# A change to a kernel

A Trainium2 kernel in raw Bass. Each change is traced through the code before it is run; then its result is given, and at the end why.

## The inputs

From the reference program:

~~~python
kernel_name = 'mk_xattn_ffn_d1_seqx_r4_8e2e26'
~~~

The reference program's inputs, by name, type and shape:

~~~text
x: float32 [4, 512, 256]
ctx_768: float32 [4, 512, 192]
L0_xattn_Wq: float32 [256, 256]
L0_xattn_bq: float32 [256]
L0_xattn_Wk: float32 [192, 256]
L0_xattn_bk: float32 [256]
L0_xattn_Wv: float32 [192, 256]
L0_xattn_bv: float32 [256]
L0_ffn_Wr: float32 [8, 256]
L0_ffn_W1: float32 [8, 1024, 256]
L0_ffn_b1: float32 [8, 1024]
L0_ffn_W2: float32 [8, 256, 1024]
L0_ffn_b2: float32 [8, 256]
~~~

## The kernel

This version passes the check below. Parts that the changes do not touch are left out, as marked.

~~~python
from contextlib import ExitStack
import concourse.bass as bass
from concourse import mybir
F32 = mybir.dt.float32
F16 = mybir.dt.float16
BF16 = mybir.dt.bfloat16
I32 = mybir.dt.int32
ALU = mybir.AluOpType
ACT = mybir.ActivationFunctionType
AX = mybir.AxisListType
P = 128
B, LQ, D = 4, 512, 256
LK, TXT = 512, 192
E, M = 8, 1024
EPS = 1e-5
SCALE = float(D) ** -0.5
QT = LQ // P
KT = LK // P
NT = B * QT
DC = D // P
MC = M // P
TXT2 = TXT - P
N = NT * P
ROW = D + 4
TR = P
REGION = TR + N
TILES = (2 * N + E * (TR - 1)) // TR
UNITS = 2 * E
RING = 3
XR = 4
HALVES = 2
MH = MC // HALVES
def projection_order():
    def steps(name, b, count):
        return [(name, b, k) for k in range(count)]
    order = steps("k", 0, DC) + steps("v", 0, KT) + steps("xt", 0, DC) + steps("q", 0, DC)
    for b in range(B):
        u = QT * b
        if b:
            order += steps("sum", u - 1, 1) + steps("x2t", b - 1, DC) + steps("logits", b - 1, 1)
        order += steps("sum", u, 1)
        if b + 1 < B:
            order += steps("k", b + 1, DC) + steps("sum", u + 1, 1) + steps("xt", b + 1, DC)
            order += steps("v", b + 1, KT) + steps("sum", u + 2, 1) + steps("q", b + 1, DC)
        if b:
            order += steps("rank", b - 1, 1)
    order += steps("sum", UNITS - 3, 1) + steps("x2t", B - 1, DC) + steps("sum", UNITS - 2, 1)
    order += steps("logits", B - 1, 1) + steps("rank", B - 1, 1) + steps("sum", UNITS - 1, 1)
    return {use: n for n, use in enumerate(order)}
def taken_by_vector(use, n):
    return use[0] == "rank" or (use[0] in ("v", "q") and n % 2 == 1)
def build(nc, x, ctxT, Wq, bq, Wk, bk, Wv, bv, WrT, W1T, b1, W2T, b2, rows, out):
    uses = projection_order()
    with ExitStack() as ctx:
        def psum(name, shape, dt=F32):
            return ctx.enter_context(nc.psum_tensor(name, shape, dt))
        def sem(name):
            return ctx.enter_context(nc.semaphore(name))
        def sb(name, shape, dt=F32, scope=ctx):
            return scope.enter_context(nc.sbuf_tensor(name, shape, dt))
        w1h = sb("w1h", [P, E, DC * M], F16)
        w1l = sb("w1l", [P, E, DC * M], F16)
        w2h = sb("w2h", [P, E, MC * D], F16)
        w2l = sb("w2l", [P, E, MC * D], F16)
        ident = sb("ident", [P, P])
        before = sb("before", [P, P], BF16)
        ones = sb("ones", [P, P], BF16)
        ones32 = sb("ones32", [P, P])
        half = sb("half", [P, NT])
# ... lines 70 to 72 left out
        b1_sb = sb("b1_sb", [P, E, MC])
# ... lines 74 to 82 left out
        down = sb("down", [P, UNITS, 2], I32)
# ... lines 84 to 87 left out
        expert_of = sb("expert_of", [P, TILES], I32)
# ... lines 89 to 93 left out
        def sa(name, shape, dt=F32):
            return sb(name, shape, dt, attn)
# ... lines 96 to 135 left out
        flat_q = qT[:].rearrange("p c n -> p (c n)")
        tile_expert = flat_q[:, 0:2 * TILES * E].rearrange("p (k t e) -> p k t e", k=2, e=E)
        by_expert = flat_k[:, 0:4 * E].rearrange("p (k e) -> p k e", e=E)
        by_tile = flat_k[:, 4 * E:4 * E + 7 * TILES].rearrange("p (k t) -> p k t", t=TILES)
        below = flat_k[:, LK:LK + E * (N // TR)].rearrange("p (e t) -> p e t", t=N // TR)
        attn.close()
        moe = ExitStack()
        def sm(name, shape, dt=F32):
            return sb(name, shape, dt, moe)
        g = sm("g", [P, 2, MC, TR])
        b2_sb = sm("b2_sb", [P, E, D])
        xt = sm("xt", [P, XR, ROW])
        xh = sm("xh", [P, 2, DC, TR], F16)
        xl = sm("xl", [P, 2, DC, TR], F16)
        gh = sm("gh", [P, 2, MC, TR], F16)
        gl = sm("gl", [P, 2, MC, TR], F16)
        y1 = sm("y1", [P, 2, D])
        y2 = sm("y2", [P, 2, D])
        gates = sm("gates", [P, 2, 3])
        moe.close()
        proj = [psum(f"proj{i}", [P, 512]) for i in range(2)]
        s_ps = [psum(f"s_ps{i}", [P, 512]) for i in range(2)]
        t_ps = [psum(f"t_ps{i}", [P, 512]) for i in range(2)]
        o_ps = [psum(f"o_ps{i}", [P, 512]) for i in range(2)]
        h_ps = [s_ps[0], s_ps[1], t_ps[0], t_ps[1]]
        y_ps = o_ps
        xT_ps = proj
        wk_in = sem("wk_in")
        w_in = sem("w_in")
# ... lines 165 to 211 left out
        turned = sem("turned")
        xs_ready = sem("xs_ready")
        h_full = sem("h_full")
        g_ready = sem("g_ready")
        gs_ready = sem("gs_ready")
        y_full = sem("y_full")
        y_ready = sem("y_ready")
        xs_high = sem("xs_high")
        g_high = sem("g_high")
        y_biased = sem("y_biased")
        marked = sem("marked")
        warmed = sem("warmed")
        def bank_of(*use):
            return proj[uses[use] % 2]
        def unit_tiles(u):
            e = u // 2
            return (w1h[:, e, :], w1l[:, e, :]) if u % 2 == 0 else (w2h[:, e, :], w2l[:, e, :])
        def rows_landed(t, slot):
            return t * (16 // XR) + (16 - slot * (16 // XR))
        block = ctx.enter_context(nc.Block())
        @block.sync
        def _(sp):
            def load_unit(u):
                if u >= RING:
                    sp.wait_ge(low_ready, u - RING + 1)
                src = W1T[u // 2] if u % 2 == 0 else W2T[u // 2]
                c = DC if u % 2 == 0 else MC
                sp.dma_start(staged[:, u % RING, :].rearrange("p (c n) -> p c n", c=c),
                             src.rearrange("(c p) n -> p c n", p=P)).then_inc(staged_in[u % RING], 16)
            def load_ctx(b):
                if b:
                    sp.wait_ge(proj_full, uses["v", b - 1, KT - 1] + 1)
                sp.dma_start(ctx_sb[:, 0, :], ctxT[b, 0:P, :]).then_inc(ctx_in, 16)
                sp.dma_start(ctx_sb[0:TXT2, 1, :], ctxT[b, P:TXT, :]).then_inc(ctx_in, 16)
            sp.dma_start(wk_sb[:, 0, :], Wk[0:P, :]).then_inc(wk_in, 16)
            sp.dma_start(wk_sb[0:TXT2, 1, :], Wk[P:TXT, :]).then_inc(wk_in, 16)
            load_ctx(0)
            sp.dma_start(x_sb[:, 0, :, :], x[0].rearrange("(t p) d -> p t d", p=P)).then_inc(x_in[0], 16)
            sp.dma_start(wv_sb[:, 0, :], Wv[0:P, :]).then_inc(w_in, 16)
            sp.dma_start(wv_sb[0:TXT2, 1, :], Wv[P:TXT, :]).then_inc(w_in, 16)
            sp.dma_start(wq_sb[:], Wq.rearrange("(c p) n -> p c n", p=P)).then_inc(w_in, 16)
            sp.dma_start(x_sb[:, 1, :, :], x[1].rearrange("(t p) d -> p t d", p=P)).then_inc(x_in[1], 16)
            sp.dma_start(wr_sb[:], WrT.rearrange("(c p) n -> p c n", p=P)).then_inc(wr_in, 16)
            for u in range(RING):
                load_unit(u)
            load_ctx(1)
            for u in range(RING, UNITS):
                if u % QT == 1 and u // QT + 1 < B:
                    load_ctx(u // QT + 1)
                load_unit(u)
            sp.wait_ge(tables_ready, 1)
            for i in range(2):
                sp.wait_ge(sent[i], 16 * NT)
            sp.wait_ge(stored, 16 * B)
            sp.wait_ge(low_ready, UNITS - 1)
            def load_rows(t, slot):
                if not isinstance(t, int) or t >= XR:
                    sp.wait_ge(added, t * 16 - (XR - 1) * 16)
                first = sp.value_load(row_of[0:1, bass.ds(t, 1)], min_val=0, max_val=E * REGION - TR)
                sp.dma_start(xt[:, slot, :], rows[bass.ds(first, TR), :]).then_inc(xt_in[slot], 16)
            for t in range(XR - 1):
                load_rows(t, t)
            sp.dma_start(b2_sb[:], b2.partition_broadcast(P)).then_inc(b2_in, 16)
            load_rows(XR - 1, XR - 1)
            with sp.Fori(XR, XR * (TILES // XR), XR) as t:
                for k in range(XR):
                    load_rows(t + k, k)
            for t in range(XR * (TILES // XR), TILES):
                load_rows(t, t % XR)
            sp.wait_ge(spare_set, 16)
            sp.wait_ge(added, 16 * TILES)
        @block.gpsimd
        def _(pool):
            nc.gpsimd.memset(ident[:], 0.0).then_inc(prep, 1)
            nc.gpsimd.memset(ones[:], 1.0).then_inc(prep, 1)
            nc.gpsimd.memset(send[0][:], 0.0).then_inc(prep, 1)
            nc.gpsimd.memset(ones32[:], 1.0)
            nc.gpsimd.memset(half[:], -0.5)
            nc.gpsimd.memset(none[:], 0.0)
            nc.gpsimd.memset(sq[:], 0.0)
            nc.gpsimd.memset(warm[:], 0.0)
            pool.wait_ge(prep, 3)
            nc.gpsimd.affine_select(out=ident[:], in_=ident[:], compare_op=ALU.not_equal, fill=1.0, base=0,
                                    pattern=[[-1, P]], channel_multiplier=1)
# ... lines 296 to 304 left out
            nc.gpsimd.iota(send[0][:, 0, D + 3:D + 4].bitcast(I32), pattern=[[0, 1]], base=N, channel_multiplier=1)
            nc.gpsimd.iota(base[:], pattern=[[REGION, E]], base=TR, channel_multiplier=0, **exact).then_inc(consts, 1)
            pool.wait_ge(consts, 1)
            for e in range(E):
                pool.dma_start(rows[e * REGION:e * REGION + TR, :], send[0][:, 0, :]).then_inc(zeros_set, 16)
            pool.dma_start(out[N:N + TR, :], send[0][:, 0, 0:D]).then_inc(spare_set, 16)
            pool.wait_ge(b_in, 48)
            pool.wait_ge(consts, 1)
            def rsqrt(which, b, var, done):
                pool.wait_ge(var, b + 1)
                nc.gpsimd.tensor_tensor(rstd[:, which, b * QT:(b + 1) * QT], vare[:, which, b * QT:(b + 1) * QT],
                                        half[:, b * QT:(b + 1) * QT], ALU.pow).then_inc(done, 1)
            def add_bv(b):
                pool.wait_ge(xn_ready, b + 1)
                for q in range(QT):
                    nc.gpsimd.tensor_tensor(x_sb[:, b % 2, q, :], x_sb[:, b % 2, q, :], bv_sb[:], ALU.add).then_inc(bv_added, 1)
            def send_rows(b, k):
                pool.wait_ge(gate_ready, b + 1)
                for q in range(QT):
                    pool.indirect_dma_start(out=rows, out_offset=bass.IndirectOffsetOnAxis(ap=place[:, b, k, q:q + 1], axis=0),
                                            in_=send[b % 2][:, q, :], in_offset=None).then_inc(sent[b % 2], 16)
            rsqrt(0, 0, ln_var, ln_rstd)
            add_bv(0)
# ... lines 328 to 338 left out
            for b in range(B - 2, B):
                send_rows(b, 0)
                send_rows(b, 1)
            pool.wait_ge(stored, 16 * B)
            pool.wait_ge(spare_set, 16)
            def scatter(t, slot):
                if not isinstance(t, int) or t:
                    pool.wait_ge(added, t * 16)
                pool.wait_ge(y_ready, t + 1)
                pool.sem_inc(scattering, 1)
                pool.indirect_dma_start(out=out, out_offset=bass.IndirectOffsetOnAxis(ap=xt[:, slot, D + 3:D + 4].bitcast(I32), axis=0),
                                        in_=y2[:, slot % 2, :], in_offset=None, compute_op=ALU.add).then_inc(added, 16)
            for t in range(3):
                scatter(t, t)
            with pool.Fori(3, TILES - 4, XR) as t:
                for k in range(XR):
                    scatter(t + k, (3 + k) % XR)
            for t in range(TILES - 4, TILES):
                scatter(t, t % XR)
        @block.tensor
        def _(pe):
            pe.wait_ge(wk_in, 32)
            def begin(use):
                n = uses[use]
                if n >= 2:
                    pe.wait_ge(proj_free[n % 2], n // 2)
                return proj[n % 2]
            def taken(use):
                pe.wait_ge(proj_free[uses[use] % 2], uses[use] // 2 + 1)
            part = [P, TXT2]
            def keys(b):
                pe.wait_ge(ctx_in, 32 * (b + 1))
                for c in range(DC):
                    bank = begin(("k", b, c))
                    for t in range(2):
                        i = nc.tensor.matmul(bank[:, 0:LK], wk_sb[0:part[t], t, c * P:(c + 1) * P],
                                             ctx_sb[0:part[t], t, :], start=(t == 0), stop=(t == 1))
                    i.then_inc(proj_full, 1)
            def values(b):
                for k in range(KT):
                    bank = begin(("v", b, k))
                    for t in range(2):
                        i = nc.tensor.matmul(bank[:, 0:D], ctx_sb[0:part[t], t, k * P:(k + 1) * P],
                                             wv_sb[0:part[t], t, :], start=(t == 0), stop=(t == 1))
                    i.then_inc(proj_full, 1)
            def turn_rows(name, b, src):
                for c in range(DC):
                    bank = begin((name, b, c))
                    for q in range(QT):
                        i = nc.tensor.transpose(bank[:, q * P:(q + 1) * P], src[:, q, c * P:(c + 1) * P], ident[:])
                    i.then_inc(proj_full, 1)
            def turn_x(b):
                pe.wait_ge(xn_ready, b + 1)
                turn_rows("xt", b, xn)
            def queries(b):
                taken(("xt", b, 0))
                taken(("xt", b, 1))
                for c in range(DC):
                    bank = begin(("q", b, c))
                    for t in range(DC):
                        i = nc.tensor.matmul(bank[:, 0:LQ], wq_sb[:, t, c * P:(c + 1) * P], normT[:, t, :],
                                             start=(t == 0), stop=(t == DC - 1))
                    i.then_inc(proj_full, 1)
            def scores(b, q):
                n = QT * b + q
                if q == 0:
                    taken(("q", b, 0))
                    taken(("q", b, 1))
                if n >= 2:
                    pe.wait_ge(p_ready, n - 1)
                for c in range(DC):
                    i = nc.tensor.matmul(s_ps[n % 2][:, 0:LK], qT[:, c, q * P:(q + 1) * P], kT[:, c, :],
                                         start=(c == 0), stop=(c == DC - 1))
                i.then_inc(s_full, 1)
            def turn_probs(b, q):
                n = QT * b + q
                pe.wait_ge(p_ready, n + 1)
                if n >= 2:
                    pe.wait_ge(pt_ready, n - 1)
                for k in range(KT):
                    i = nc.tensor.transpose(t_ps[n % 2][:, k * P:(k + 1) * P], probs[:, n % 2, k * P:(k + 1) * P], ident[:])
                i.then_inc(t_full, 1)
            def attend(b, q):
                n = QT * b + q
                pe.wait_ge(pt_ready, n + 1)
                if n >= 2:
                    pe.wait_ge(x2_ready, n - 1)
                for k in range(KT):
                    i = nc.tensor.matmul(o_ps[n % 2][:, 0:D], probsT[:, n % 2, k, :], v_sb[:, k, :],
                                         start=(k == 0), stop=(k == KT - 1))
                i.then_inc(o_full, 1)
            def turn_normal(b):
                pe.wait_ge(xn2_ready, b + 1)
                turn_rows("x2t", b, send[b % 2])
            def logits(b):
                bank = begin(("logits", b, 0))
                taken(("x2t", b, 0))
                taken(("x2t", b, 1))
                for q in range(QT):
                    for c in range(DC):
                        i = nc.tensor.matmul(bank[:, q * E:(q + 1) * E], normT[:, c, q * P:(q + 1) * P],
                                             wr_sb[:, c, :], start=(c == 0), stop=(c == DC - 1))
                i.then_inc(proj_full, 1)
            def ranks(b):
                bank = begin(("rank", b, 0))
                pe.wait_ge(chosen_ready, b + 1)
                m = chosen[:].rearrange("p q e -> p (q e)")
                n = QT * E
# ... lines 447 to 454 left out
            def add_all(u):
                pe.wait_ge(squared, u + 1)
                bank = begin(("sum", u, 0))
                nc.tensor.matmul(bank[:, 0:2], ones32[:], sq[:, u, :], start=True, stop=True).then_inc(proj_full, 1)
            keys(0)
            pe.wait_ge(w_in, 48)
            values(0)
            pe.wait_ge(consts, 1)
            turn_x(0)
            queries(0)
            pe.wait_ge(wr_in, 16)
            pe.wait_ge(b1q_ready, 1)
            for b in range(B):
                last = b == B - 1
# ... lines 469 to 501 left out
            turn_normal(B - 1)
            add_all(UNITS - 2)
            logits(B - 1)
            ranks(B - 1)
            add_all(UNITS - 1)
            pe.wait_ge(tables_ready, 1)
            def turn_tile(t, slot):
                pe.wait_ge(xt_in[slot], rows_landed(t, slot))
                for c in range(DC):
                    i = nc.tensor.transpose(xT_ps[slot % 2][:, c * TR:(c + 1) * TR],
                                            xt[:, slot, c * P:(c + 1) * P], ident[:])
                i.then_inc(turned, 1)
            def hidden(t, slot):
                e = pe.value_load(expert_of[0:1, bass.ds(t, 1)], min_val=0, max_val=E - 1)
                pe.wait_ge(xs_ready, t + 1)
                for m in range(MC):
                    bank = h_ps[slot % 2 * HALVES + m // MH]
                    k = 0
                    for w, r in ((w1h, xh), (w1h, xl), (w1l, xh)):
                        for c in range(DC):
                            at = c * M + m * P
                            i = nc.tensor.matmul(bank[:, (m % MH) * TR:(m % MH + 1) * TR],
                                                 w[:, bass.ds(e, 1), at:at + P].rearrange("p a n -> p (a n)"),
                                                 r[:, slot % 2, c, :], start=(k == 0), stop=(k == 3 * DC - 1))
                            k += 1
                    if m % MH == MH - 1:
                        i.then_inc(h_full, 1)
            def second(t, slot):
                e = pe.value_load(expert_of[0:1, bass.ds(t, 1)], min_val=0, max_val=E - 1)
                if not isinstance(t, int) or t >= 2:
                    pe.wait_ge(y_biased, t - 1)
                for m in range(MC):
                    if m % MH == 0:
                        pe.wait_ge(gs_ready, t * HALVES + (m // MH + 1))
                    for k, (l, w) in enumerate(((gh, w2h), (gh, w2l), (gl, w2h))):
                        i = nc.tensor.matmul(y_ps[slot % 2][:, 0:D], l[:, slot % 2, m, :],
                                             w[:, bass.ds(e, 1), m * D:(m + 1) * D].rearrange("p a n -> p (a n)"),
                                             start=(m == 0 and k == 0), stop=(m == MC - 1 and k == 2))
                i.then_inc(y_full, 1)
            def tile(t, phase, ahead):
                if ahead > 1:
                    turn_tile(t + 2, (phase + 2) % XR)
                if ahead > 0:
                    hidden(t + 1, (phase + 1) % XR)
                second(t, phase)
            turn_tile(0, 0)
            turn_tile(1, 1)
            pe.wait_ge(low_ready, UNITS)
            hidden(0, 0)
            for t in range(3):
                tile(t, t, 2)
            with pe.Fori(3, TILES - 4, XR) as t:
                for k in range(XR):
                    tile(t + k, (3 + k) % XR, 2)
            for t in range(TILES - 4, TILES):
                tile(t, t % XR, min(2, TILES - 1 - t))
        @block.scalar
        def _(act):
            act.dma_start(bk_sb[:], bk).then_inc(bk_in, 16)
            act.dma_start(bq_sb[:], bq).then_inc(b_in, 16)
            act.dma_start(b1_sb[:], b1).then_inc(b_in, 16)
            act.dma_start(bv_sb[:], bv.partition_broadcast(P)).then_inc(b_in, 16)
            act.wait_ge(bk_in, 16)
            def take(use, out_ap, in_ap, bias=None, scale=1.0):
                n = uses[use]
                if taken_by_vector(use, n):
                    return
                act.wait_ge(proj_full, n + 1)
                if bias is None:
                    nc.scalar.activation(out_ap, in_ap, ACT.Copy, scale=scale).then_inc(proj_free[n % 2], 1)
                else:
                    nc.scalar.activation(out_ap, in_ap, ACT.Identity, bias=bias, scale=scale).then_inc(proj_free[n % 2], 1)
            def soft(b, q):
                n = QT * b + q
                act.wait_ge(max_ready, n + 1)
                if n >= 2:
                    act.wait_ge(t_full, n - 1)
                nc.scalar.activation(probs[:, n % 2, :], s_ps[n % 2][:, 0:LK], ACT.Exp, bias=negmax[:, n:n + 1],
                                     accum_out=rowsum[:, n:n + 1]).then_inc(p_ready, 1)
            def take_turned(b, q):
                n = QT * b + q
                act.wait_ge(t_full, n + 1)
                if n >= 2:
                    act.wait_ge(o_full, n - 1)
                nc.scalar.activation(probsT[:, n % 2, :, :].rearrange("p a b -> p (a b)"), t_ps[n % 2][:],
                                     ACT.Copy).then_inc(pt_ready, 1)
            def square(u):
                act.wait_ge(staged_in[u % RING], 16 * (u // RING + 1))
                nc.scalar.activation(unit_tiles(u)[1].bitcast(BF16), staged[:, u % RING, :], ACT.Square,
                                     accum_out=sq[:, u, 0:1]).then_inc(squared, 1)
            def high(u):
                act.wait_ge(scale_ready, u + 1)
                nc.scalar.activation(unit_tiles(u)[0], staged[:, u % RING, :], ACT.Copy,
                                     scale=up[:, u, 0:1].bitcast(F32)).then_inc(high_ready, 1)
            def exps(b):
                act.wait_ge(lz_ready, b + 1)
                nc.scalar.activation(ez[:], less_top[:], ACT.Exp).then_inc(ez_ready, 1)
            def keys(b):
                for c in range(DC):
                    take(("k", b, c), kT[:, c, :], bank_of("k", b, c)[:, 0:LK], bias=bk_sb[:, c:c + 1])
            def values(b):
                for k in range(KT):
                    take(("v", b, k), v_sb[:, k, :], bank_of("v", b, k)[:, 0:D])
            def queries(b):
                for c in range(DC):
                    take(("q", b, c), qT[:, c, :], bank_of("q", b, c)[:, 0:LQ], bias=bqs_sb[:, c:c + 1], scale=SCALE)
            def turned_rows(name, b):
                for c in range(DC):
                    take((name, b, c), normT[:, c, :], bank_of(name, b, c)[:])
            def store(b):
                act.wait_ge(x2_ready, QT * (b + 1))
                if b:
                    act.wait_ge(stored, 16 * b)
                act.dma_start(out[b * LQ:(b + 1) * LQ, :].rearrange("(t p) d -> p t d", p=P),
                              x_sb[:, b % 2, :, :]).then_inc(stored, 16)
            def load_x(b):
                act.wait_ge(xn2_ready, b - 1)
                act.wait_ge(stored, 16 * (b - 1))
                act.dma_start(x_sb[:, b % 2, :, :], x[b].rearrange("(t p) d -> p t d", p=P)).then_inc(x_in[b % 2], 16)
            keys(0)
            values(0)
            turned_rows("xt", 0)
            act.wait_ge(bqs_ready, 1)
            queries(0)
            act.wait_ge(consts, 1)
            def take_logits(b):
                take(("logits", b, 0), lg[:].rearrange("p a b -> p (a b)"), bank_of("logits", b, 0)[:, 0:QT * E])
# ... lines 629 to 668 left out
            turned_rows("x2t", B - 1)
            square(UNITS - 2)
            take_logits(B - 1)
            exps(B - 1)
            high(UNITS - 2)
            square(UNITS - 1)
            high(UNITS - 1)
            def gelu_table():
                nc.scalar.activation(warm[:, 1:2], warm[:, 0:1], ACT.Gelu).then_inc(warmed, 1)
            gelu_table()
            act.wait_ge(warmed, 1)
            act.wait_ge(tables_ready, 1)
            def gelus(t, u):
                e = act.value_load(expert_of[0:1, bass.ds(t, 1)], min_val=0, max_val=E - 1)
                for s in range(HALVES):
                    act.wait_ge(h_full, t * HALVES + (s + 1))
                    for m in range(s * MH, (s + 1) * MH):
                        i = nc.scalar.activation(g[:, u, m, :], h_ps[u * HALVES + s][:, (m % MH) * TR:(m % MH + 1) * TR], ACT.Gelu,
                                                 bias=b1_sb[:, bass.ds(e, 1), m:m + 1].rearrange("p a n -> p (a n)"),
                                                 scale=down[:, bass.ds(e * 2, 1), 0:1].rearrange("p a n -> p (a n)").bitcast(F32))
                    i.then_inc(g_ready, 1)
            gelus(0, 0)
            with act.Fori(1, TILES - 1, 2) as t:
                gelu_table()
                gelus(t, 1)
                act.wait_ge(warmed, (t + 3) // 2)
                gelus(t + 1, 0)
        @block.vector
        def _(dve):
            links = [0]
            def link(ins):
                links[0] += 1
                ins.then_inc(chain, 1)
                dve.wait_ge(chain, links[0])
            def set_out():
                dve.wait_ge(b_in, 48)
                dve.wait_ge(consts, 1)
                nc.vector.tensor_scalar(bqs_sb[:], bq_sb[:], SCALE, None, ALU.mult).then_inc(bqs_ready, 1)
                link(nc.vector.tensor_tensor(b1q[:], b1_sb[:], b1_sb[:], ALU.mult))
                link(nc.vector.tensor_scalar(b1q[:], b1q[:], 4.0, None, ALU.mult))
                nc.vector.tensor_reduce(sq[:].rearrange("p (e k) c -> p e k c", k=2)[:, :, 0, 1], b1q[:], AX.X,
                                        ALU.add).then_inc(b1q_ready, 1)
                link(nc.vector.tensor_copy(nextrow[:, 0, :], base[:]))
            def take(use, out_ap, in_ap, *ops):
                n = uses[use]
                if not taken_by_vector(use, n):
                    return
                dve.wait_ge(proj_full, n + 1)
                if ops:
                    nc.vector.tensor_scalar(out_ap, in_ap, *ops).then_inc(proj_free[n % 2], 1)
                else:
                    nc.vector.tensor_copy(out_ap, in_ap).then_inc(proj_free[n % 2], 1)
            def aggregate(which, b, ready, done):
                dve.wait_ge(ready, QT * (b + 1))
                for q in range(QT):
                    i = nc.vector.bn_aggr(mv[:, which, QT * b + q, :], stats[:, which, QT * b + q, :])
                link(i)
                tiles = slice(QT * b, QT * (b + 1))
                nc.vector.tensor_scalar(vare[:, which, tiles], mv[:, which, tiles, 1], EPS, None, ALU.add).then_inc(done, 1)
            def normal(which, b, q, dst, src):
                n = QT * b + q
                return nc.vector.tensor_scalar(dst, src, mv[:, which, n, 0:1], rstd[:, which, n:n + 1],
                                               ALU.subtract, ALU.mult)
            def ln1_moments(b):
                dve.wait_ge(x_in[b % 2], 16 * (b // 2 + 1))
                for q in range(QT):
                    nc.vector.bn_stats(stats[:, 0, QT * b + q, :], x_sb[:, b % 2, q, :]).then_inc(stats1_ready, 1)
                aggregate(0, b, stats1_ready, ln_var)
            def ln1_apply(b):
                dve.wait_ge(ln_rstd, b + 1)
                if b:
                    dve.wait_ge(proj_full, uses["xt", b - 1, 1] + 1)
                for q in range(QT):
                    i = normal(0, b, q, xn[:, q, :], x_sb[:, b % 2, q, :])
                i.then_inc(xn_ready, 1)
            def ln2_apply(b):
                dve.wait_ge(ln2_rstd, b + 1)
                if b >= 2:
                    dve.wait_ge(sent[b % 2], 32 * QT * (b // 2))
                if b == 0:
                    dve.wait_ge(zeros_set, 16 * E)
                    dve.wait_ge(spare_set, 16)
                for q in range(QT):
                    i = normal(1, b, q, send[b % 2][:, q, 0:D], x_sb[:, b % 2, q, :])
                i.then_inc(xn2_ready, 1)
            def row_max(b, q):
                n = QT * b + q
                dve.wait_ge(s_full, n + 1)
                nc.vector.tensor_reduce(negmax[:, n:n + 1], s_ps[n % 2][:, 0:LK], AX.X, ALU.max,
                                        negate=True).then_inc(max_ready, 1)
            def invert(b, q):
                n = QT * b + q
                dve.wait_ge(p_ready, n + 1)
                nc.vector.reciprocal(rowinv[:, n:n + 1], rowsum[:, n:n + 1]).then_inc(inv_ready, 1)
            def residual(b, q):
                n = QT * b + q
                dve.wait_ge(inv_ready, n + 1)
                dve.wait_ge(o_full, n + 1)
                dve.wait_ge(bv_added, n + 1)
                nc.vector.scalar_tensor_tensor(out=x_sb[:, b % 2, q, :], in0=o_ps[n % 2][:, 0:D], scalar=rowinv[:, n:n + 1],
                                               in1=x_sb[:, b % 2, q, :], op0=ALU.mult, op1=ALU.add).then_inc(x2_ready, 1)
                dve.wait_ge(x2_ready, n + 1)
                nc.vector.bn_stats(stats[:, 1, n, :], x_sb[:, b % 2, q, :]).then_inc(stats2_ready, 1)
            def scale(u):
                n = uses["sum", u, 0]
                dve.wait_ge(proj_full, n + 1)
# ... lines 775 to 783 left out
            def low(u):
                dve.wait_ge(high_ready, u + 1)
                hi, lo = unit_tiles(u)
                nc.vector.scalar_tensor_tensor(out=lo, in0=staged[:, u % RING, :], scalar=up[:, u, 0:1].bitcast(F32),
                                               in1=hi, op0=ALU.mult, op1=ALU.subtract).then_inc(low_ready, 1)
            def wide(a):
                return a.unsqueeze(2).to_broadcast([P, QT, E])
            def route_logits(b):
                n = uses["logits", b, 0]
                dve.wait_ge(proj_free[n % 2], n // 2 + 1)
                link(nc.vector.tensor_reduce(top[:], lg[:], AX.X, ALU.max))
                nc.vector.tensor_tensor(less_top[:], lg[:], wide(top[:]), ALU.subtract).then_inc(lz_ready, 1)
            def route_first(b):
                dve.wait_ge(lz_ready, b + 1)
                link(nc.vector.scalar_tensor_tensor(out=first_at[:], in0=less_top[:], scalar=0.0, in1=rank8[:],
                                                    op0=ALU.is_equal, op1=ALU.mult))
                link(nc.vector.tensor_reduce(first8[:], first_at[:], AX.X, ALU.max))
                link(nc.vector.tensor_tensor(first_one[:], rank8[:], wide(first8[:]), ALU.is_equal))
# ... lines 802 to 812 left out
            def route_gates(b):
                to = send[b % 2]
                link(nc.vector.tensor_tensor(exp_sum[:], first_exp[:], second_exp[:], ALU.add))
                link(nc.vector.reciprocal(exp_inv[:], exp_sum[:]))
                nc.vector.tensor_tensor(to[:, :, D], first_exp[:], exp_inv[:], ALU.mult)
                nc.vector.tensor_tensor(to[:, :, D + 1], second_exp[:], exp_inv[:], ALU.mult)
                nc.vector.tensor_copy(to[:, :, D + 2], first8[:])
                nc.vector.tensor_copy(to[:, :, D + 3].bitcast(I32), token[:, QT * b:QT * (b + 1)])
# ... lines 821 to 832 left out
            def keys(b):
                for c in range(DC):
                    take(("k", b, c), kT[:, c, :], bank_of("k", b, c)[:, 0:LK], bk_sb[:, c:c + 1], None, ALU.add)
            def values(b, chunks=range(KT)):
                for k in chunks:
                    take(("v", b, k), v_sb[:, k, :], bank_of("v", b, k)[:, 0:D])
            def queries(b):
                for c in range(DC):
                    take(("q", b, c), qT[:, c, :], bank_of("q", b, c)[:, 0:LQ], bq_sb[:, c:c + 1], SCALE, ALU.add, ALU.mult)
# ... lines 842 to 912 left out
            def per_tile(a):
                return a.unsqueeze(2).to_broadcast([P, TILES, E])
            def per_expert(a):
                return a.unsqueeze(1).to_broadcast([P, TILES, E])
# ... lines 917 to 934 left out
            link(nc.vector.tensor_reduce(first_tile, product, AX.X, ALU.add))
            link(nc.vector.tensor_scalar(less_tile, less_tile, float(TR), None, ALU.subtract))
            link(nc.vector.tensor_tensor(offset, tile_no[:], first_tile, ALU.subtract))
            link(nc.vector.tensor_scalar(offset, offset, float(TR), None, ALU.mult))
            link(nc.vector.tensor_tensor(start, offset, less_tile, ALU.min))
            link(nc.vector.tensor_scalar(region, mine, float(REGION), float(TR), ALU.mult, ALU.add))
            nc.vector.tensor_tensor(row_of[:], start, region, ALU.add)
            link(nc.vector.tensor_tensor(again[:], offset, start, ALU.subtract))
            nc.vector.tensor_scalar(fresh[:], again[:], lane[:], None, ALU.is_le).then_inc(tables_ready, 1)
            low(UNITS - 1)
            for u in range(0, UNITS, 2):
                nc.vector.tensor_tensor(undo[:, u // 2:u // 2 + 1], down[:, u, 1:2].bitcast(F32),
                                        down[:, u + 1, 0:1].bitcast(F32), ALU.mult)
            dve.wait_ge(tables_ready, 1)
            def take_tile(t, u):
                dve.wait_ge(turned, t + 1)
                src = xT_ps[u][:, 0:DC * TR].rearrange("p (c n) -> p c n", c=DC)
                nc.vector.tensor_copy(xh[:, u], src).then_inc(xs_high, 1)
                dve.wait_ge(xs_high, t + 1)
                nc.vector.tensor_tensor(xl[:, u], src, xh[:, u], ALU.subtract).then_inc(xs_ready, 1)
            def split(t, u):
                e = dve.value_load(expert_of[0:1, bass.ds(t, 1)], min_val=0, max_val=E - 1)
                by = up[:, bass.ds(e * 2, 1), 1:2].rearrange("p a n -> p (a n)").bitcast(F32)
                for s in range(HALVES):
                    dve.wait_ge(g_ready, t * HALVES + (s + 1))
                    m = slice(s * MH, (s + 1) * MH)
                    nc.vector.tensor_scalar(gh[:, u, m, :], g[:, u, m, :], by, None, ALU.mult).then_inc(g_high, 1)
                    dve.wait_ge(g_high, t * HALVES + (s + 1))
                    nc.vector.scalar_tensor_tensor(out=gl[:, u, m, :], in0=g[:, u, m, :], scalar=by, in1=gh[:, u, m, :],
                                                   op0=ALU.mult, op1=ALU.subtract).then_inc(gs_ready, 1)
            def mark(t, slot):
                u = slot % 2
                first, second, choice = (xt[:, slot, D + k:D + k + 1] for k in range(3))
                rank = rank_of[:, bass.ds(t, 1)]
                nc.vector.scalar_tensor_tensor(out=gates[:, u, 0:1], in0=choice, scalar=rank, in1=first,
                                               op0=ALU.is_equal, op1=ALU.mult).then_inc(marked, 1)
                nc.vector.scalar_tensor_tensor(out=gates[:, u, 1:2], in0=choice, scalar=rank, in1=second,
                                               op0=ALU.not_equal, op1=ALU.mult).then_inc(marked, 1)
                dve.wait_ge(marked, t * 3 + 2)
                nc.vector.scalar_tensor_tensor(out=gates[:, u, 2:3], in0=gates[:, u, 0:1], scalar=gates[:, u, 1:2],
                                               in1=fresh[:, bass.ds(t, 1)], op0=ALU.add, op1=ALU.mult).then_inc(marked, 1)
            def result(t, u):
                e = dve.value_load(expert_of[0:1, bass.ds(t, 1)], min_val=0, max_val=E - 1)
                dve.wait_ge(y_full, t + 1)
                nc.vector.scalar_tensor_tensor(out=y1[:, u, :], in0=y_ps[u][:, 0:D], scalar=undo[:, bass.ds(e, 1)],
                                               in1=b2_sb[:, bass.ds(e, 1), :].rearrange("p a n -> p (a n)"),
                                               op0=ALU.mult, op1=ALU.add).then_inc(y_biased, 1)
                if not isinstance(t, int) or t >= 2:
                    dve.wait_ge(added, t * 16 - 16)
                dve.wait_ge(y_biased, t + 1)
                dve.wait_ge(marked, t * 3 + 3)
                nc.vector.tensor_scalar(y2[:, u, :], y1[:, u, :], gates[:, u, 2:3], None, ALU.mult).then_inc(y_ready, 1)
            def tile(t, phase, ahead):
                if ahead > 1:
                    take_tile(t + 2, phase % 2)
                if ahead > 0:
                    split(t + 1, (phase + 1) % 2)
                mark(t, phase)
                result(t, phase % 2)
            take_tile(0, 0)
            take_tile(1, 1)
            dve.wait_ge(b2_in, 16)
            split(0, 0)
            for t in range(3):
                tile(t, t, 2)
            with dve.Fori(3, TILES - 4, XR) as t:
                for k in range(XR):
                    tile(t + k, (3 + k) % XR, 2)
            for t in range(TILES - 4, TILES):
                tile(t, t % XR, min(2, TILES - 1 - t))
def kernel(x, ctx_768, L0_xattn_Wq, L0_xattn_bq, L0_xattn_Wk, L0_xattn_bk, L0_xattn_Wv, L0_xattn_bv,
           L0_ffn_Wr, L0_ffn_W1, L0_ffn_b1, L0_ffn_W2, L0_ffn_b2):
    import numpy as np
    from concourse import bacc
    from concourse.bass_utils import run_bass_kernel_spmd
    def lay(a, *axes):
        a = np.asarray(a)
        return np.ascontiguousarray(a.transpose(*axes) if axes else a)
    arrays = {
        "x": lay(x),
        "ctxT": lay(ctx_768, 0, 2, 1),
        "Wq": lay(L0_xattn_Wq),
        "bq": lay(np.asarray(L0_xattn_bq).reshape(DC, P), 1, 0),
        "Wk": lay(L0_xattn_Wk),
        "bk": lay(np.asarray(L0_xattn_bk).reshape(DC, P), 1, 0),
        "Wv": lay(L0_xattn_Wv),
        "bv": lay(L0_xattn_bv),
        "WrT": lay(L0_ffn_Wr, 1, 0),
        "W1T": lay(L0_ffn_W1, 0, 2, 1),
        "b1": lay(np.asarray(L0_ffn_b1).reshape(E, MC, P), 2, 0, 1),
        "W2T": lay(L0_ffn_W2, 0, 2, 1),
        "b2": lay(L0_ffn_b2),
    }
    nc = bacc.Bacc("TRN2", target_bir_lowering=False, num_devices=1)
    args = [nc.dram_tensor(n, a.shape, mybir.dt.from_np(a.dtype), kind="ExternalInput").ap() for n, a in arrays.items()]
    out = nc.dram_tensor("out", (N + TR, D), F32, kind="ExternalOutput").ap()
    rows = nc.dram_tensor("rows", (E * REGION, ROW), F32).ap()
    build(nc, *args, rows, out)
    r = run_bass_kernel_spmd(nc, [arrays], core_ids=[0])
    return r.results[0]["out"][:N].reshape(B, LQ, D)
~~~

## The check

Each version is built for the chip and then run in the instruction-level simulator with its race detector on. The run must end, and the outputs must be finite and agree with the reference within bounds. A version can fail by a data race, a semaphore race, a deadlock, NaN or inf, wrong values, a read of memory that it has not written, or a refusal by the build. The simulator fills memory that was never written with NaN and refuses most reads of bytes that still belong to an earlier tile. The race detector takes semaphore waits and drains, with what follows from them, as order. Queue order serves between TensorE's matmuls and transposes, except in the row-tile case below; on another engine it does not order a compute instruction's write after an earlier compute instruction's read, whatever the distance. It also counts as data races, when nothing orders them, two engines on one PSUM bank and 32-partition quadrant, reads included; two matmuls from different row tiles of one tiling mode into one bank and quadrant; and two Pool instructions in which different Q7 cores both read or both write the same 16 partitions, the cores being counted from each operand's start partition. A wait on an engine's compute instruction covers its earlier compute instructions. Most reads of SBUF or PSUM bytes last written under another tensor's name are refused, padding included.

## Change 1, to the kernel above

~~~diff
--- before.py
+++ after.py
@@ -27,7 +27,12 @@
 TILES = (2 * N + E * (TR - 1)) // TR
 UNITS = 2 * E
 RING = 3
-XR = 4
+XR = 8
+QUARTERS = 4
+MQ = MC // QUARTERS
+LAG = 2
+HEAD = 5
+TAIL = HEAD + XR * ((TILES - 2 - HEAD) // XR)
 HALVES = 2
 MH = MC // HALVES
 def projection_order():
@@ -145,8 +150,7 @@
         g = sm("g", [P, 2, MC, TR])
         b2_sb = sm("b2_sb", [P, E, D])
         xt = sm("xt", [P, XR, ROW])
-        xh = sm("xh", [P, 2, DC, TR], F16)
-        xl = sm("xl", [P, 2, DC, TR], F16)
+        xs = sm("xs", [P, 2, DC, 2, TR], F16)
         gh = sm("gh", [P, 2, MC, TR], F16)
         gl = sm("gl", [P, 2, MC, TR], F16)
         y1 = sm("y1", [P, 2, D])
@@ -273,7 +277,7 @@
                 load_rows(t, t)
             sp.dma_start(b2_sb[:], b2.partition_broadcast(P)).then_inc(b2_in, 16)
             load_rows(XR - 1, XR - 1)
-            with sp.Fori(XR, XR * (TILES // XR), XR) as t:
+            with sp.Fori(XR, XR * (TILES // XR) - XR + 1, XR) as t:
                 for k in range(XR):
                     load_rows(t + k, k)
             for t in range(XR * (TILES // XR), TILES):
@@ -348,12 +352,12 @@
                 pool.sem_inc(scattering, 1)
                 pool.indirect_dma_start(out=out, out_offset=bass.IndirectOffsetOnAxis(ap=xt[:, slot, D + 3:D + 4].bitcast(I32), axis=0),
                                         in_=y2[:, slot % 2, :], in_offset=None, compute_op=ALU.add).then_inc(added, 16)
-            for t in range(3):
+            for t in range(HEAD):
                 scatter(t, t)
-            with pool.Fori(3, TILES - 4, XR) as t:
+            with pool.Fori(HEAD, TAIL - XR + 1, XR) as t:
                 for k in range(XR):
-                    scatter(t + k, (3 + k) % XR)
-            for t in range(TILES - 4, TILES):
+                    scatter(t + k, (HEAD + k) % XR)
+            for t in range(TAIL, TILES):
                 scatter(t, t % XR)
         @block.tensor
         def _(pe):
@@ -511,50 +515,65 @@
                     i = nc.tensor.transpose(xT_ps[slot % 2][:, c * TR:(c + 1) * TR],
                                             xt[:, slot, c * P:(c + 1) * P], ident[:])
                 i.then_inc(turned, 1)
-            def hidden(t, slot):
-                e = pe.value_load(expert_of[0:1, bass.ds(t, 1)], min_val=0, max_val=E - 1)
-                pe.wait_ge(xs_ready, t + 1)
+            def expert(t):
+                return pe.value_load(expert_of[0:1, bass.ds(t, 1)], min_val=0, max_val=E - 1)
+            def hidden(t, m, slot, e):
+                bank = h_ps[m // MQ]
+                if m % MQ == 0 and (not isinstance(t, int) or t):
+                    pe.wait_ge(g_ready, t * QUARTERS + (m // MQ + 1 - QUARTERS))
+                for k, (w, half) in enumerate(((w1h, 0), (w1h, 1), (w1l, 0))):
+                    for c in range(DC):
+                        at = c * M + m * P
+                        i = nc.tensor.matmul(bank[:, (m % MQ) * TR:(m % MQ + 1) * TR],
+                                             w[:, bass.ds(e, 1), at:at + P].rearrange("p a n -> p (a n)"),
+                                             xs[:, slot % 2, c, half, :], start=(k == 0 and c == 0),
+                                             stop=(k == 2 and c == DC - 1))
+                if m % MQ == MQ - 1:
+                    i.then_inc(h_full, 1)
+            def second(t, m, slot, e):
+                if m % MH == 0:
+                    pe.wait_ge(gs_ready, t * HALVES + (m // MH + 1))
+                for k, (l, w) in enumerate(((gh, w2h), (gh, w2l), (gl, w2h))):
+                    i = nc.tensor.matmul(y_ps[slot % 2][:, 0:D], l[:, slot % 2, m, :],
+                                         w[:, bass.ds(e, 1), m * D:(m + 1) * D].rearrange("p a n -> p (a n)"),
+                                         start=(m == 0 and k == 0), stop=(m == MC - 1 and k == 2))
+                if m == MC - 1:
+                    i.then_inc(y_full, 1)
+            def tile(t, phase, ahead, e_before):
+                e = expert(t)
+                if ahead > 0:
+                    e_next = expert(t + 1)
+                    pe.wait_ge(xs_ready, t + 2)
                 for m in range(MC):
-                    bank = h_ps[slot % 2 * HALVES + m // MH]
-                    k = 0
-                    for w, r in ((w1h, xh), (w1h, xl), (w1l, xh)):
-                        for c in range(DC):
-                            at = c * M + m * P
-                            i = nc.tensor.matmul(bank[:, (m % MH) * TR:(m % MH + 1) * TR],
-                                                 w[:, bass.ds(e, 1), at:at + P].rearrange("p a n -> p (a n)"),
-                                                 r[:, slot % 2, c, :], start=(k == 0), stop=(k == 3 * DC - 1))
-                            k += 1
-                    if m % MH == MH - 1:
-                        i.then_inc(h_full, 1)
-            def second(t, slot):
-                e = pe.value_load(expert_of[0:1, bass.ds(t, 1)], min_val=0, max_val=E - 1)
-                if not isinstance(t, int) or t >= 2:
-                    pe.wait_ge(y_biased, t - 1)
-                for m in range(MC):
-                    if m % MH == 0:
-                        pe.wait_ge(gs_ready, t * HALVES + (m // MH + 1))
-                    for k, (l, w) in enumerate(((gh, w2h), (gh, w2l), (gl, w2h))):
-                        i = nc.tensor.matmul(y_ps[slot % 2][:, 0:D], l[:, slot % 2, m, :],
-                                             w[:, bass.ds(e, 1), m * D:(m + 1) * D].rearrange("p a n -> p (a n)"),
-                                             start=(m == 0 and k == 0), stop=(m == MC - 1 and k == 2))
-                i.then_inc(y_full, 1)
-            def tile(t, phase, ahead):
-                if ahead > 1:
-                    turn_tile(t + 2, (phase + 2) % XR)
-                if ahead > 0:
-                    hidden(t + 1, (phase + 1) % XR)
-                second(t, phase)
+                    if ahead > 0:
+                        hidden(t + 1, m, (phase + 1) % XR, e_next)
+                    if ahead > 1 and m == LAG:
+                        turn_tile(t + 2, (phase + 2) % XR)
+                    if m >= LAG:
+                        if m == LAG and (not isinstance(t, int) or t >= 2):
+                            pe.wait_ge(y_biased, t - 1)
+                        second(t, m - LAG, phase, e)
+                    elif not isinstance(t, int) or t:
+                        second(t - 1, m + MC - LAG, (phase - 1) % XR, e_before)
+                return e
             turn_tile(0, 0)
             turn_tile(1, 1)
             pe.wait_ge(low_ready, UNITS)
-            hidden(0, 0)
-            for t in range(3):
-                tile(t, t, 2)
-            with pe.Fori(3, TILES - 4, XR) as t:
+            e = expert(0)
+            pe.wait_ge(xs_ready, 1)
+            for m in range(MC):
+                hidden(0, m, 0, e)
+            for t in range(HEAD):
+                e = tile(t, t, 2, e)
+            with pe.Fori(HEAD, TAIL - XR + 1, XR) as t:
+                e = expert(t - 1)
                 for k in range(XR):
-                    tile(t + k, (3 + k) % XR, 2)
-            for t in range(TILES - 4, TILES):
-                tile(t, t % XR, min(2, TILES - 1 - t))
+                    e = tile(t + k, (HEAD + k) % XR, 2, e)
+            e = expert(TAIL - 1)
+            for t in range(TAIL, TILES):
+                e = tile(t, t % XR, min(2, TILES - 1 - t), e)
+            for m in range(MC - LAG, MC):
+                second(TILES - 1, m, (TILES - 1) % XR, e)
         @block.scalar
         def _(act):
             act.dma_start(bk_sb[:], bk).then_inc(bk_in, 16)
@@ -678,21 +697,33 @@
             gelu_table()
             act.wait_ge(warmed, 1)
             act.wait_ge(tables_ready, 1)
-            def gelus(t, u):
+            def take_high(t, u):
+                act.wait_ge(turned, t + 1)
+                if not isinstance(t, int) or t >= 2:
+                    act.wait_ge(h_full, t * QUARTERS - QUARTERS)
+                nc.scalar.activation(xs[:, u, :, 0, :], xT_ps[u][:, 0:DC * TR].rearrange("p (c n) -> p c n", c=DC),
+                                     ACT.Copy).then_inc(xs_high, 1)
+            def gelus(t, u, ahead):
                 e = act.value_load(expert_of[0:1, bass.ds(t, 1)], min_val=0, max_val=E - 1)
-                for s in range(HALVES):
-                    act.wait_ge(h_full, t * HALVES + (s + 1))
-                    for m in range(s * MH, (s + 1) * MH):
-                        i = nc.scalar.activation(g[:, u, m, :], h_ps[u * HALVES + s][:, (m % MH) * TR:(m % MH + 1) * TR], ACT.Gelu,
+                for s in range(QUARTERS):
+                    act.wait_ge(h_full, t * QUARTERS + (s + 1))
+                    for m in range(s * MQ, (s + 1) * MQ):
+                        i = nc.scalar.activation(g[:, u, m, :], h_ps[s][:, (m % MQ) * TR:(m % MQ + 1) * TR], ACT.Gelu,
                                                  bias=b1_sb[:, bass.ds(e, 1), m:m + 1].rearrange("p a n -> p (a n)"),
                                                  scale=down[:, bass.ds(e * 2, 1), 0:1].rearrange("p a n -> p (a n)").bitcast(F32))
                     i.then_inc(g_ready, 1)
-            gelus(0, 0)
-            with act.Fori(1, TILES - 1, 2) as t:
+                    if s == 1 and ahead:
+                        take_high(t + 1, 1 - u)
+            take_high(0, 0)
+            take_high(1, 1)
+            gelus(0, 0, False)
+            with act.Fori(1, TILES - 2, 2) as t:
                 gelu_table()
-                gelus(t, 1)
+                gelus(t, 1, True)
                 act.wait_ge(warmed, (t + 3) // 2)
-                gelus(t + 1, 0)
+                gelus(t + 1, 0, True)
+            gelus(TILES - 2, 1, True)
+            gelus(TILES - 1, 0, False)
         @block.vector
         def _(dve):
             links = [0]
@@ -946,22 +977,19 @@
                 nc.vector.tensor_tensor(undo[:, u // 2:u // 2 + 1], down[:, u, 1:2].bitcast(F32),
                                         down[:, u + 1, 0:1].bitcast(F32), ALU.mult)
             dve.wait_ge(tables_ready, 1)
-            def take_tile(t, u):
-                dve.wait_ge(turned, t + 1)
-                src = xT_ps[u][:, 0:DC * TR].rearrange("p (c n) -> p c n", c=DC)
-                nc.vector.tensor_copy(xh[:, u], src).then_inc(xs_high, 1)
+            def take_low(t, u):
                 dve.wait_ge(xs_high, t + 1)
-                nc.vector.tensor_tensor(xl[:, u], src, xh[:, u], ALU.subtract).then_inc(xs_ready, 1)
-            def split(t, u):
+                nc.vector.tensor_tensor(xs[:, u, :, 1, :], xT_ps[u][:, 0:DC * TR].rearrange("p (c n) -> p c n", c=DC),
+                                        xs[:, u, :, 0, :], ALU.subtract).then_inc(xs_ready, 1)
+            def split(t, u, s):
                 e = dve.value_load(expert_of[0:1, bass.ds(t, 1)], min_val=0, max_val=E - 1)
                 by = up[:, bass.ds(e * 2, 1), 1:2].rearrange("p a n -> p (a n)").bitcast(F32)
-                for s in range(HALVES):
-                    dve.wait_ge(g_ready, t * HALVES + (s + 1))
-                    m = slice(s * MH, (s + 1) * MH)
-                    nc.vector.tensor_scalar(gh[:, u, m, :], g[:, u, m, :], by, None, ALU.mult).then_inc(g_high, 1)
-                    dve.wait_ge(g_high, t * HALVES + (s + 1))
-                    nc.vector.scalar_tensor_tensor(out=gl[:, u, m, :], in0=g[:, u, m, :], scalar=by, in1=gh[:, u, m, :],
-                                                   op0=ALU.mult, op1=ALU.subtract).then_inc(gs_ready, 1)
+                dve.wait_ge(g_ready, t * QUARTERS + (s + 1) * (QUARTERS // HALVES))
+                m = slice(s * MH, (s + 1) * MH)
+                nc.vector.tensor_scalar(gh[:, u, m, :], g[:, u, m, :], by, None, ALU.mult).then_inc(g_high, 1)
+                dve.wait_ge(g_high, t * HALVES + (s + 1))
+                nc.vector.scalar_tensor_tensor(out=gl[:, u, m, :], in0=g[:, u, m, :], scalar=by, in1=gh[:, u, m, :],
+                                               op0=ALU.mult, op1=ALU.subtract).then_inc(gs_ready, 1)
             def mark(t, slot):
                 u = slot % 2
                 first, second, choice = (xt[:, slot, D + k:D + k + 1] for k in range(3))
@@ -985,22 +1013,24 @@
                 dve.wait_ge(marked, t * 3 + 3)
                 nc.vector.tensor_scalar(y2[:, u, :], y1[:, u, :], gates[:, u, 2:3], None, ALU.mult).then_inc(y_ready, 1)
             def tile(t, phase, ahead):
+                u = phase % 2
+                split(t, u, 1)
                 if ahead > 1:
-                    take_tile(t + 2, phase % 2)
+                    take_low(t + 2, u)
                 if ahead > 0:
-                    split(t + 1, (phase + 1) % 2)
+                    split(t + 1, 1 - u, 0)
                 mark(t, phase)
-                result(t, phase % 2)
-            take_tile(0, 0)
-            take_tile(1, 1)
+                result(t, u)
+            take_low(0, 0)
+            take_low(1, 1)
             dve.wait_ge(b2_in, 16)
-            split(0, 0)
-            for t in range(3):
+            split(0, 0, 0)
+            for t in range(HEAD):
                 tile(t, t, 2)
-            with dve.Fori(3, TILES - 4, XR) as t:
+            with dve.Fori(HEAD, TAIL - XR + 1, XR) as t:
                 for k in range(XR):
-                    tile(t + k, (3 + k) % XR, 2)
-            for t in range(TILES - 4, TILES):
+                    tile(t + k, (HEAD + k) % XR, 2)
+            for t in range(TAIL, TILES):
                 tile(t, t % XR, min(2, TILES - 1 - t))
 def kernel(x, ctx_768, L0_xattn_Wq, L0_xattn_bq, L0_xattn_Wk, L0_xattn_bk, L0_xattn_Wv, L0_xattn_bv,
            L0_ffn_Wr, L0_ffn_W1, L0_ffn_b1, L0_ffn_W2, L0_ffn_b2):
~~~

### Trace

1. Hunks, in order.
 - Constants: XR 4→8, with QUARTERS=4, MQ=2, LAG=2, HEAD=5 and TAIL added.
 - `xh`, `xl` become one `xs` [P,2,DC,2,TR] F16; `xt` doubles through XR.
 - SP: new `Fori` end for `load_rows`.
 - Pool: `scatter` split at HEAD and TAIL.
 - PE: `hidden` and `second` work per m and are interleaved; h banks are indexed by quarter; new wait on `g_ready`; `e` carried between tiles.
 - ACT: `take_high` writes `xs` half 0 and increments `xs_high`; `gelus` in quarters; the last two tiles leave the loop.
 - DVE: `take_low`; `split` per half; `tile` reordered.

2. Loop bounds. N=2048, so TILES=(4096+1016)//128=39 and TAIL=5+8*(32//8)=37.
 - `Fori(HEAD, TAIL - XR + 1, XR)` is Fori(5,30,8): 5, 13, 21, 29, covering 5..36. Tiles 37 and 38 follow with ahead 1 and 0.
 - SP has Fori(8,25,8): 8, 16, 24, covering 8..31, then 32..38.
 - ACT has Fori(1,37,2): 1..35, covering 1..36, then 37 and 38.
 - Does an end that is not a whole number of steps work? The old `act.Fori(1, TILES - 1, 2)` spans 37 in steps of 2 and must make 19 trips to reach tile 38, so a partial step counts as a trip. Each tile occurs once on each engine.

3. Slots. At t=5+8j, `(HEAD + k) % XR` equals (t+k)%8; parity follows because 8 is even. `rows_landed` is 2t+16-2*slot: tile 3 gives 16, tile 11 gives 32. `load_rows(8)` waits `added` for 16*(8-7)=16, so scatter 0 has completed; that scatter follows y_ready, the marks and the transposes. The length of `xt_in` is on a left-out line and cannot be settled here.

4. Space and overlay. `xs` is 2048 bytes, what `xh` and `xl` took together; `xt` goes from 4160 to 8320 bytes. The moe tensors reach about 39 KB. They reuse the closed attn scope, where the visible buffers alone (x_sb, qT, kT, probs, probsT, v_sb, staged and so on) appear larger, so the peak should not move. The exact attn layout is left out.
 - Can the shifted tensors hit bytes still in use? SP loads `xt` only after `tables_ready`, all `sent`, `stored`, and `low_ready` 15. ACT writes `xs` only after `turned`, so behind all of those. The one remaining old reader is unit 15: `high(15)` on ACT and `low(15)` on DVE, both reading ring slot 15%3=0.
 - Slot 0 is 8192 bytes, and `g`, still first and also 8192 bytes, is written only after PE's `low_ready` 16. This fits staged being first in attn, with `xt` then from 16384 to 24704 and `xs` behind it, clear of slot 0. The layout is not printed, so this is likely rather than proved.

5. xT banks. `turn_tile(t+2)` writes `xT_ps[t%2]` in `tile(t)` at m=2, after `pe.wait_ge(xs_ready, t + 2)`. That count includes `take_low(t)`, which waited on `xs_high` t+1, so both readers of the bank are done. ACT and DVE never read one bank together: `take_low(t)` starts after `take_high(t)`, and `take_high(t+1)` uses the other bank. Closed.

6. `xs` reuse. Does `take_high(2)` overwrite operands of `hidden(0)`? It waits `h_full` ≥ 2*4-4=4, the end of tile 0's four quarters. `hidden(0)` itself waited on `xs_ready` 1, so the DVE read of half 0 is covered as well. For t=38 the wait is 148=4*37, the end of tile 36. DVE's half 1 write follows through `xs_high`. Both halves are written in full before PE reads them under the name `xs`.

7. h banks. A bank is now shared by consecutive tiles. `hidden(t+1, m)` waits `g_ready` ≥ 4(t+1)+(q+1-4)=4t+q+1, gelu quarter q of tile t: for tile 1, q=0 this is 1; for tile 38, q=3 it is 152. ACT reads quarter s after `h_full` 4t+s+1, which marks the second of the bank's two m groups. Each group finishes before the next starts, so the start that clears the bank's written bits harms no open sum: per the Trainium skill's PSUM page, only bits are cleared, not data. The open `second` group lies in an o_ps bank, which the hidden matmuls and transposes never touch.

8. g, gh, gl reuse under the lag. Does gelu of tile t overwrite `g[u]` before `split(t-2, u, 1)` has read it? The first `h_full` of tile t comes at `tile(t-1)`, m=1. `second(t-2, 4)`, in `tile(t-2)` at m=6, had waited `gs_ready` 2(t-2)+2. Covered.
 - `split(t,u,0)` writes `gh` after `g_ready` 4t+2, hence after `hidden(t,3)` in `tile(t-1)`. The last `second(t-2,6)` and `(t-2,7)` are issued at m=0 and m=1 of that tile, so the `h_full` at m=3 covers them. The increment at m=1 precedes `second(t-2,7)`, but no split acts on that one alone.

9. y banks. `second(t,0)` comes at m=2 and waits `y_biased` t-1, so `result(t-2)` has read the bank. `second(t-1,6..7)` uses the other bank. `start` and `stop` still bracket m=0,k=0 to m=7,k=2; tile 38 is finished by the trailing `second` calls with `e` of tile 38.

10. Deadlock, middle tile t. PE `tile(t)` reaches m=3 needing `xs_ready` t+2 and `gs_ready` 2t+1 (both from DVE `tile(t-1)`), `y_biased` t-1 (DVE `tile(t-2)`) and `g_ready` up to 4t+2. That yields `turned` t+3 and `h_full` 4t+6. ACT `gelus(t+1)` then does two quarters and `take_high(t+2)`, whose `h_full` wait 4t+4 was met by PE in `tile(t-1)`. DVE `tile(t)`: `split(t,1)` needs gelu t complete, fed by PE `tile(t-1)`; `take_low(t+2)` and `split(t+1,0)` are fed by the above.
 - `result(t)` needs `y_full` t+1, now given at PE `tile(t+1)`, m=1. That tile waits `xs_ready` t+3, and `take_low(t+2)` stands before `result(t)` on DVE. No cycle.
 - Start: ACT does `take_high` 0 and 1 before `gelus(0)`; PE turns both before waiting `low_ready` 16; DVE runs `low(15)` first. End: `tile(37)` has ahead 1, and `gelus(37)` supplies `take_high(38)`.

11. DVE's own reuse. Is the write of `gates[u]` in `mark(t)` ordered after `result(t-2)` has read it? Queue order would not serve. The `g_high` wait in `split(t,u,1)` is on an instruction later than `result(t-1)`, so it covers both. Tile 38 still has `split(38,1)` ahead of `mark`. `g_high` counts run 1 for (0,0), 2 for (0,1), 3 for (1,0), matching 2t+s+1. `y2` reuse keeps its `added` wait.

12. Operands and names. ACT reads PSUM fp32 and writes F16 to SBUF; DVE has one PSUM input and one SBUF input; PE takes a contiguous F16 row of 128. `half` in `hidden` is local to that function, so the Pool tensor `half` is untouched. `e` is loaded anew inside and after the `Fori`, so no loop-local value leaks out. Copy shares the Gelu set: the ScalarE page lists copy as filler in every set. A Gelu after the loop opens a new block without `gelu_table`; the skill says that a load is put before every activation that needs one. `warmed` waits: t=1 needs 2, t=35 needs 19, with 1+18 increments.

13. Weighing. No fault is found in counts, order or cycles. The riskiest new access is ACT's write of `xs` half 0 over the operands of tile t-2, closed by `act.wait_ge(h_full, t * QUARTERS - QUARTERS)`. What remains is the unseen attn layout under the shifted tensors, the length of `xt_in`, and the builder's handling of more live registers on PE. The forecast is a pass.

Verdict before the run: it passes the check (chance of passing: 83 in 100).

### Result

The version passed the check.

## Why change 1 passed

A near version failed with a data race:

~~~text
PsumBankConflict: PSUM bank conflict (core 0): Activation READ(s_ps0) and the earlier PE WRITE(s_ps0) both use PSUM bank 2, partitions 0-31, and nothing orders them: the earlier instruction is PE instruction #388 and engine Activation is only synchronized with PE instructions through #378.
Prior Instruction I-1487 :  PE Matmult out=[dt.float32@s_ps0_set+256:[[512, 128], [1, 128]]] in=[dt.float16@xs_set+384:[[1024, 128], [1, 128]], dt.float16@w1h_set:R[PE_tmp_1483][[16384, 128], [1, 128]]] start_tensor_calc=False stop_tensor_calc=False tile_size=(128, 128) tile_position=(0, 0) 
[cut]
~~~

From that version to this one (the hunks that bear on the fault; 3 others are left out):

~~~diff
--- before.py
+++ after.py
@@ -29,4 +29,7 @@
 RING = 3
 XR = 8
+QUARTERS = 4
+MQ = MC // QUARTERS
+LAG = 2
 HEAD = 5
 TAIL = HEAD + XR * ((TILES - 2 - HEAD) // XR)
@@ -515,14 +518,17 @@
             def expert(t):
                 return pe.value_load(expert_of[0:1, bass.ds(t, 1)], min_val=0, max_val=E - 1)
-            def hidden(m, slot, e):
-                bank = h_ps[slot % 2 * HALVES + m // MH]
+            def hidden(t, m, slot, e):
+                bank = h_ps[m // MQ]
+                if m % MQ == 0 and (not isinstance(t, int) or t):
+                    pe.wait_ge(g_ready, t * QUARTERS + (m // MQ + 1 - QUARTERS))
                 for k, (w, half) in enumerate(((w1h, 0), (w1h, 1), (w1l, 0))):
                     for c in range(DC):
                         at = c * M + m * P
-                        i = nc.tensor.matmul(bank[:, (m % MH) * TR:(m % MH + 1) * TR],
+                        i = nc.tensor.matmul(bank[:, (m % MQ) * TR:(m % MQ + 1) * TR],
                                              w[:, bass.ds(e, 1), at:at + P].rearrange("p a n -> p (a n)"),
                                              xs[:, slot % 2, c, half, :], start=(k == 0 and c == 0),
                                              stop=(k == 2 and c == DC - 1))
-                i.then_inc(h_full, 1)
+                if m % MQ == MQ - 1:
+                    i.then_inc(h_full, 1)
             def second(t, m, slot, e):
                 if m % MH == 0:
@@ -687,17 +701,17 @@
                 act.wait_ge(turned, t + 1)
                 if not isinstance(t, int) or t >= 2:
-                    act.wait_ge(h_full, t * MC - MC)
+                    act.wait_ge(h_full, t * QUARTERS - QUARTERS)
                 nc.scalar.activation(xs[:, u, :, 0, :], xT_ps[u][:, 0:DC * TR].rearrange("p (c n) -> p c n", c=DC),
                                      ACT.Copy).then_inc(xs_high, 1)
             def gelus(t, u, ahead):
                 e = act.value_load(expert_of[0:1, bass.ds(t, 1)], min_val=0, max_val=E - 1)
-                for m in range(MC):
-                    act.wait_ge(h_full, t * MC + (m + 1))
-                    i = nc.scalar.activation(g[:, u, m, :], h_ps[u * HALVES + m // MH][:, (m % MH) * TR:(m % MH + 1) * TR], ACT.Gelu,
-                                             bias=b1_sb[:, bass.ds(e, 1), m:m + 1].rearrange("p a n -> p (a n)"),
-                                             scale=down[:, bass.ds(e * 2, 1), 0:1].rearrange("p a n -> p (a n)").bitcast(F32))
-                    if m % MH == MH - 1:
-                        i.then_inc(g_ready, 1)
-                    if m == 2 and ahead:
+                for s in range(QUARTERS):
+                    act.wait_ge(h_full, t * QUARTERS + (s + 1))
+                    for m in range(s * MQ, (s + 1) * MQ):
+                        i = nc.scalar.activation(g[:, u, m, :], h_ps[s][:, (m % MQ) * TR:(m % MQ + 1) * TR], ACT.Gelu,
+                                                 bias=b1_sb[:, bass.ds(e, 1), m:m + 1].rearrange("p a n -> p (a n)"),
+                                                 scale=down[:, bass.ds(e * 2, 1), 0:1].rearrange("p a n -> p (a n)").bitcast(F32))
+                    i.then_inc(g_ready, 1)
+                    if s == 1 and ahead:
                         take_high(t + 1, 1 - u)
             take_high(0, 0)
~~~

The place most easily broken is the sharing of the four `h_ps` banks between TensorE, which writes the hidden tiles, and ScalarE, which reads them for the Gelu. With hidden work now interleaved per m, two m groups fall in one bank. The version keeps them apart at quarter grain: `if m % MQ == MQ - 1:` raises `h_full` only after the bank's second m, ACT waits `t * QUARTERS + (s + 1)` before reading `h_ps[s]`, and PE waits `g_ready` 4t+q+1 before the next tile refills that bank.

The near version raised `h_full` after every m while four m groups shared `h_ps[u * HALVES + m // MH]`, and ACT waited only `t * MC + (m + 1)`. ACT could thus read one column block while PE wrote the next in the same bank. The message shows this: PE writes `s_ps0` at +256, the third 128-column block, and Activation, synchronized only through PE #378, reads `s_ps0` with nothing ordering it after #388. Which block ACT was reading is not printed; it is likely an earlier one.

The deciding rule, that two engines must not be on one bank and quadrant unordered, stands in the message and in the Trainium skill's PSUM page, disjoint columns included.

On a chip. No chip run of this version is shown, and a pass in the simulator leaves that open.

The trace in hindsight. The forecast was right. Step 7 decided it: `h_full` 4t+s+1 "marks the second of the bank's two m groups", with the `g_ready` wait 4t+q+1 for the refill (1 for tile 1, q=0; 152 for tile 38, q=3); both recount correctly. Step 4 inferred the attn layout and step 3 left the length of `xt_in` open; both rest on left-out lines. The pass settles for the simulator that neither breaks the check, and likewise the loop ends of step 2 and the register doubt of step 13.

To carry over. When matmul work is split into finer pieces whose completion another engine awaits, check that each awaited increment comes after the last write to the whole PSUM bank and quadrant, not just to the columns about to be read, and that the refill waits for the reader.
